# A change to a kernel

A Trainium2 kernel in raw Bass. Each change is traced through the code before it is run; then its result is given, and at the end why.

## The inputs

From the reference program:

~~~python
kernel_name = 'mk_vit_tower_cls_d1_tok_img512_r4_086c2f'
~~~

The reference program's inputs, by name, type and shape:

~~~text
x: float32 [64, 2, 104, 104]
cls_tok: float32 [1, 1, 128]
L0_tok_gamma: float32 [10, 104, 104]
L0_tok_beta: float32 [10, 104, 104]
L0_tok_W: float32 [128, 10, 8, 8]
L0_tok_b: float32 [128]
L0_attn_Wq: float32 [128, 128]
L0_attn_Wk: float32 [128, 128]
L0_attn_Wv: float32 [128, 128]
L0_attn_memory0: float32 [128, 128]
L0_ffn_W: float32 [7, 160, 160]
L0_ffn_b: float32 [7, 160]
~~~

## The kernel

This version passes the check below. Parts that the changes do not touch are left out, as marked.

~~~python
from contextlib import ExitStack
import concourse.bass as bass
from concourse import mybir
F32 = mybir.dt.float32
F32R = mybir.dt.float32r
ALU = mybir.AluOpType
ACT = mybir.ActivationFunctionType
AX = mybir.AxisListType
P = 128
B = 64
E = 128
S = 104
HALF = 4
N = S // (2 * HALF)
PATCHES = N * N
SHIFTS = 5
LR = 0.01
LN_EPS = 1e-5
TOK_EPS = 1e-7
PIXELS = 2 * SHIFTS * S * S
TILES = (PATCHES + 1) // 2
PER_GROUP = 4
GROUPS = (TILES + PER_GROUP - 1) // PER_GROUP
TOKENS = 2 * PER_GROUP
COLS = TOKENS * B
EARLY = 7
LEAD = 2
START = -LEAD * PER_GROUP
CONV_END = 71
ROW_SLOTS = 4
ROW = (N + N + 1) * B
RING = 2 * N
G_SLOTS = 10
VALUE_SLOTS = 6
STATE_SLOTS = 4
H_SLOTS = 4
H2_SLOTS = 4
OUT_SLOTS = 3
PRODUCTS = 3
TERM_ROWS = PRODUCTS * TOKENS * 2
STAT_CHUNKS = [(0, 28), (28, 24), (52, 12), (64, 16), (80, 12), (92, 12)]
STATS = [(0, 4, "mid", 3), (100, 4, "mid", 3), (0, 4, "edge", 2), (100, 4, "edge", 2),
         (4, 48, "edge", 3), (52, 48, "edge", 3)] + [(4 * q, 4, "mid", 5) for q in range(1, 25)]
WQ, WK, WV, MEM, IDENT, SAME, BIAS, OWN = range(8)
def tokens_of(g):
    return range(TOKENS * g, min(TOKENS * g + TOKENS, PATCHES))
def tiles_of(g):
    return range(PER_GROUP * g, min(PER_GROUP * g + PER_GROUP, TILES))
def pieces(g):
    cuts, out = [tokens_of(g)[0], tokens_of(g)[-1] + 1], []
    cuts[1:1] = [t for t in tokens_of(g)[1:] if t % RING == 0]
    for a, z in zip(cuts, cuts[1:]):
        mid = a + (z - a + 1) // 2 if z - a > 4 else z
        out += [(a, mid - a)] + ([(mid, z - mid)] if mid < z else [])
    return out
def conv_items(g):
    return [(g, s, a, n) for s in range(SHIFTS) for a, n in pieces(g)]
LATE_ITEMS = [item for g in range(EARLY, GROUPS) for item in conv_items(g)]
LATE_COST = [n for _, _, _, n in LATE_ITEMS]
def late_item_step(i):
    share = sum(LATE_COST[:i]) / sum(LATE_COST)
    first = 0.14
    if share < first:
        return START + int(share / first * -START)
    return int((share - first) / (1 - first) * CONV_END)
ITEM_STEPS = [late_item_step(i) for i in range(len(LATE_ITEMS))]
GROUP_STEP = {g: max(st for (gi, _, _, _), st in zip(LATE_ITEMS, ITEM_STEPS) if gi == g) for g in range(EARLY, GROUPS)}
def last_group_of_row(r):
    return (N * r + N - 1) // TOKENS
def scale_step(r, s):
    g = last_group_of_row(r - 2)
    if g < EARLY:
        return START
    return 1 + max(st for (gi, si, _, _), st in zip(LATE_ITEMS, ITEM_STEPS) if gi == g and si == s)
EARLY_ROWS = 5
LATE_SCALES = [(r, s, scale_step(r, s)) for r in range(EARLY_ROWS, N) for s in range(SHIFTS)]
def tower(nc, x_rows, x_windows, first_offsets, gamma, beta, weight, smalls, cls_tok, out, parked):
    with ExitStack() as ctx:
        def sb(name, shape, dtype=F32):
            return ctx.enter_context(nc.sbuf_tensor(name, shape, dtype))
        def pb(name):
            return ctx.enter_context(nc.psum_tensor(name, [P, 512], F32))
        def sem(name):
            return ctx.enter_context(nc.semaphore(name))
# ... lines 85 to 91 left out
        g_t = sb("g_t", [P, G_SLOTS, COLS])
# ... lines 93 to 96 left out
        state = sb("state", [P, STATE_SLOTS, 2, E])
# ... lines 98 to 123 left out
        cls_result = sb("cls_result", [P, E])
# ... lines 125 to 127 left out
        rho = sb("rho", [P, TILES + 1])
# ... lines 129 to 132 left out
        ln2_gain = sb("ln2_gain", [P, TILES + 1])
        ln2_shift = sb("ln2_shift", [P, TILES + 1])
# ... lines 135 to 137 left out
        h2 = [spare[:, (H_SLOTS + i) * width:(H_SLOTS + i + 1) * width] for i in range(H2_SLOTS)]
        result = [spare[:, (H_SLOTS + H2_SLOTS + i) * width:(H_SLOTS + H2_SLOTS + i + 1) * width]
                  for i in range(OUT_SLOTS)]
# ... lines 141 to 144 left out
        out_ps = [pb("out0"), pb("out1")]
# ... lines 146 to 157 left out
        stored = [sem(f"stored{i}") for i in range(OUT_SLOTS)]
        cls_stored = sem("cls_stored")
# ... lines 160 to 202 left out
        state_ready = sem("state_ready")
        out_done = sem("out_done")
        h2_ready = sem("h2_ready")
        ln2_stats_ready = sem("ln2_stats_ready")
        ln2_mv_ready = sem("ln2_mv_ready")
        ln2_var_ready = sem("ln2_var_ready")
        ln2_rstd_ready = sem("ln2_rstd_ready")
        ln2_affine_ready = sem("ln2_affine_ready")
        result_ready = sem("result_ready")
        def tile_no(t):
            return t + 2
        def ln2_cols(g):
            return (0 if g == 0 else tiles_of(g)[0] + 1), tiles_of(g)[-1] + 2
        def wait_scaled(eng, s, a, n):
            last = (a + n - 1) // N
            if a // N == 0:
                eng.wait_ge(scaled_first, s + 1)
            if last > 0:
                eng.wait_ge(scaled_rows, SHIFTS * (last - 1) + s + 1)
        def wait_group(eng, g):
            if g < EARLY:
                eng.wait_ge(g_whole, g + 1)
            else:
                eng.wait_ge(g_ready, g + 1)
        def tile_of(buf, slots, t):
            at = (t % PER_GROUP) * E
            return buf[t // PER_GROUP % slots][:, at:at + E]
        def scale_shift(eng, r, s):
            offsets = (r if s < 3 else r - 1) % ROW_SLOTS
            right = N + (s - 1) % 2
            window = rows[:, r % ROW_SLOTS, 0:N] if s == 0 else rows[:, offsets, right:right + N]
            gains = gam[:, s, r * N:r * N + N].unsqueeze(2).to_broadcast([P, N, B])
            at = r % 2 * N
            return eng.tensor_tensor(scaled[:, s, at:at + N], window, gains, ALU.mult)
        block = ctx.enter_context(nc.Block())
        @block.sync
        def _(sp):
            def load_row(r):
                if r >= ROW_SLOTS:
                    sp.wait_ge(scaled_rows, SHIFTS * (r - 3))
                sp.dma_start(rows[:, r % ROW_SLOTS], x_windows[:, r]).then_inc(row_in[r % ROW_SLOTS], 16)
            def load_images(i):
                row, count = STAT_CHUNKS[i]
                sp.dma_start(images[:, row:row + count], x_rows[:, row:row + count]).then_inc(images_in[i], 16)
            def mix(t):
                sp.wait_ge(vr_ready, tile_no(t))
                if t >= 0:
                    sp.dma_start(mixed[0:B, t % VALUE_SLOTS], values[0:B, t % VALUE_SLOTS]).then_inc(
                        mixed_in[t % VALUE_SLOTS], 16)
                if t + 1 < TILES:
                    after = (t + 1) % VALUE_SLOTS
                    sp.dma_start(mixed[B:P, after], values[B:P, t % VALUE_SLOTS]).then_inc(mixed_in[after], 16)
            def store(g):
                sp.wait_ge(result_ready, g + 1)
                count = len(tiles_of(g))
                block_of = result[g % OUT_SLOTS].rearrange("p (k e) -> p k e", e=E)
                for half in range(2 if count > 1 else 1):
                    sp.dma_start(out[:, bass.ds(1 + TOKENS * g + half, count, 2)],
                                 block_of[half * B:half * B + B, 0:count]).then_inc(stored[g % OUT_SLOTS], 16)
            sp.dma_start(gam[:], gamma).then_inc(gamma_in, 16)
            sp.dma_start(rows[:, ROW_SLOTS - 1, N:2 * N + 1], first_offsets).then_inc(first_offsets_in, 16)
            load_row(0)
            sp.dma_start(wt[:], weight).then_inc(weight_in, 16)
            load_images(0)
            load_row(1)
            sp.dma_start(bet[:], beta).then_inc(beta_in, 16)
            load_images(1)
            load_row(2)
            for i in range(2, len(STAT_CHUNKS)):
                load_images(i)
            sp.wait_ge(scaled_first, SHIFTS)
            load_row(3)
            mix(-1)
            for r in range(4, EARLY_ROWS):
                load_row(r)
            next_row = EARLY_ROWS
            for t in range(START, TILES + 2):
                while next_row < N and (next_row - 3 < EARLY_ROWS or scale_step(next_row - 3, SHIFTS - 1) < t):
                    load_row(next_row)
                    next_row += 1
                if 0 <= t + PER_GROUP < TILES:
                    mix(t + PER_GROUP)
                if t % PER_GROUP == 0 and t // PER_GROUP >= 3:
                    g = t // PER_GROUP - 3
                    if g == 0:
                        sp.wait_ge(result_ready, 1)
                        sp.dma_start(out[:, 0], cls_result[B:P]).then_inc(cls_stored, 16)
                    store(g)
            for g in range((TILES + 1) // PER_GROUP - 2, GROUPS):
                store(g)
            for i in range(OUT_SLOTS):
                total = sum(16 * (2 if len(tiles_of(g)) > 1 else 1) for g in range(GROUPS) if g % OUT_SLOTS == i)
                sp.wait_ge(stored[i], total)
            sp.wait_ge(cls_stored, 16)
        @block.tensor
        def _(pe):
            def conv(item):
                g, s, a, n = item
                if s == 0 and a == tokens_of(g)[0] and g >= 2:
                    pe.wait_ge(g_ready, g - 1)
                wait_scaled(pe, s, a, n)
                at, first = (a - tokens_of(g)[0]) * B, s == 0 and a == tokens_of(g)[0]
                last = pe.matmul(conv_ps[g % 2][:, at:at + n * B], wt[:, s], scaled[:, s, a % RING:a % RING + n],
                                 start=first, stop=(g < EARLY and s == SHIFTS - 1), skip_group_check=True)
                if a + n == tokens_of(g)[-1] + 1:
                    last.then_inc(conv_step, 1)
                    if s == SHIFTS - 1 and g >= EARLY:
                        cols = len(tokens_of(g)) * B
                        pe.matmul(conv_ps[g % 2][:, 0:cols], terms[:, g], own_scales[:, 0:cols], start=False, stop=True,
                                  skip_group_check=True).then_inc(group_done, 1)
            def conv_shifts(g, a, z):
                for item in conv_items(g):
                    if a <= item[1] < z:
                        conv(item)
            def late_conv(t, half):
                share = [i for i, st in enumerate(ITEM_STEPS) if st == t]
                mid = (len(share) + 1) // 2
                for i in share[:mid] if half == 0 else share[mid:]:
                    conv(LATE_ITEMS[i])
            def early(g):
                if g > 0:
                    pe.wait_ge(g_whole, g)
                pe.matmul(terms_ps[:, 0:COLS], terms[:, g], own_scales[:], start=True, stop=True).then_inc(early_terms, 1)
            def turn(g):
                wait_group(pe, g)
                if g > 0:
                    pe.wait_ge(h_ready, g)
                for i in range(len(tiles_of(g))):
                    last = pe.transpose(turn_ps[:, i * E:i * E + E], g_t[:, g % G_SLOTS, i * E:i * E + E], small[:, IDENT])
                last.then_inc(turned, 1)
            def vr(t):
                g, at = t // PER_GROUP, (t % PER_GROUP) * E
                pe.wait_ge(low_ready, g + 1)
                pe.wait_ge(vr_ready, tile_no(t) - 1)
                for i, (x, w) in enumerate(((g_low, w_high), (g_high, w_low), (g_high, w_high))):
                    last = pe.matmul(vr_ps[:, 0:2 * E], x[:, g % 2, at:at + E], w[:], start=(i == 0), stop=(i == 2))
                last.then_inc(vr_done, 1)
            def update(t):
                pe.wait_ge(state_ready, tile_no(t) - 1)
                pe.wait_ge(mixed_in[t % VALUE_SLOTS], 32 * (t // VALUE_SLOTS + 1))
                last = pe.matmul(state_ps[:, 0:E], mixed[:, t % VALUE_SLOTS, 0], mixed[:, t % VALUE_SLOTS, 1],
                                 start=False, stop=False, skip_group_check=True)
                if t < TILES - 1:
                    last = pe.matmul(state_ps[:, E:2 * E], values[:, t % VALUE_SLOTS, 0], values[:, t % VALUE_SLOTS, 1],
                                     start=False, stop=False, skip_group_check=True)
                last.then_inc(state_done, 1)
            def read(t):
                pe.wait_ge(state_ready, tile_no(t))
                if t > 0:
                    pe.wait_ge(h2_ready, tile_no(t - 2))
                at = (t % PER_GROUP) * E
                pe.matmul(out_ps[t % 2][:, 0:2 * E], g_t[:, t // PER_GROUP % G_SLOTS, at:at + E],
                          state[:, t % STATE_SLOTS], start=True, stop=True).then_inc(out_done, 1)
            def step(t):
                g, i = t // PER_GROUP, t % PER_GROUP
                if t >= 0:
                    update(t)
                if i == 0 and g + LEAD < GROUPS:
                    turn(g + LEAD)
                late_conv(t, 0)
                if 0 <= t + PER_GROUP < TILES:
                    vr(t + PER_GROUP)
                if i == 1 and g + LEAD + 1 < EARLY:
                    early(g + LEAD + 1)
                late_conv(t, 1)
                if t >= 0:
                    read(t)
            pe.wait_ge(small_in, 16)
            pe.wait_ge(centered, 3)
            pe.matmul(out_ps[0][:, 0:E], wk_c[:], wq_c[:], start=True, stop=True, skip_group_check=True)
            pe.matmul(out_ps[0][:, E:2 * E], center[:], small[:, WV], start=True, stop=True,
                      skip_group_check=True).then_inc(products_done, 1)
            pe.matmul(state_ps[:, 0:E], wq_c[:], small[:, MEM], start=True, stop=False, skip_group_check=True)
            pe.matmul(state_ps[:, E:2 * E], wq_c[:], small[:, MEM], start=False, stop=False, skip_group_check=True)
            pe.wait_ge(weight_in, 16)
            conv_shifts(0, 0, SHIFTS)
            pe.wait_ge(cls_t_ready, 1)
            pe.wait_ge(w_vr_ready, 2)
            pe.matmul(vr_ps[:, 0:2 * E], cls_t[:], w_vr[:], start=True, stop=True).then_inc(vr_done, 1)
            conv_shifts(1, 0, SHIFTS)
            pe.wait_ge(vr_ready, 1)
            pe.matmul(state_ps[:, E:2 * E], values[:, VALUE_SLOTS - 1, 0], values[:, VALUE_SLOTS - 1, 1], start=False,
                      stop=False, skip_group_check=True).then_inc(state_done, 1)
            pe.wait_ge(gamma_in, 16)
            pe.wait_ge(beta_in, 16)
# ... lines 388 to 401 left out
            pe.matmul(out_ps[1][:, 0:E], cls_t[:], state[:, STATE_SLOTS - 1, 1], start=True,
                      stop=True).then_inc(out_done, 1)
            for g in range(3, EARLY - 1):
                conv_shifts(g, 0, SHIFTS)
            conv_shifts(EARLY - 1, 0, 2)
            pe.wait_ge(sums_ready, 2)
            pe.matmul(out_ps[0][:, 2 * E:2 * E + 2], small[:, SAME], sums[:], start=True,
                      stop=True).then_inc(image_sums_done, 1)
            conv_shifts(EARLY - 1, 2, 4)
            pe.wait_ge(scale_cols_ready, 2)
            pe.matmul(out_ps[0][:, 0:B], scale_cols[:], small[:, IDENT, 0:B], start=True,
                      stop=True).then_inc(scale_rows_done, 1)
            conv_shifts(EARLY - 1, 4, SHIFTS)
            pe.wait_ge(own_scales_ready, 1)
# ... lines 416 to 421 left out
        def _(act):
            def group_out(g):
                cols = len(tokens_of(g)) * B
                if g < EARLY:
                    act.wait_ge(conv_step, SHIFTS * (g + 1))
                else:
                    act.wait_ge(group_done, g - EARLY + 1)
                if g >= G_SLOTS:
                    act.wait_ge(out_done, tile_no(tiles_of(g - G_SLOTS)[-1]))
                act.copy(g_t[:, g % G_SLOTS, 0:cols], conv_ps[g % 2][:, 0:cols]).then_inc(g_ready, 1)
            def high(g):
                wait_group(act, g)
                if g >= 2:
                    act.wait_ge(vr_done, tile_no(tiles_of(g - 2)[-1]))
                cols = len(tiles_of(g)) * E
                act.copy(g_high[:, g % 2, 0:cols], g_t[:, g % G_SLOTS, 0:cols]).then_inc(high_ready, 1)
            def rows_out(g):
                act.wait_ge(turned, g + 1)
                if g >= H_SLOTS:
                    act.wait_ge(h2_ready, tile_no(tiles_of(g - H_SLOTS)[-1]))
                cols = len(tiles_of(g)) * E
                act.activation(h[g % H_SLOTS][:, 0:cols], turn_ps[:, 0:cols], ACT.Identity,
                               scale=moments[:, 4:5]).then_inc(h_ready, 1)
            def values_out(t):
                act.wait_ge(vr_done, tile_no(t))
                act.wait_ge(rho_ready, t // PER_GROUP + 2)
                act.activation(values[:, t % VALUE_SLOTS].rearrange("p a e -> p (a e)"), vr_ps[:, 0:2 * E], ACT.Identity,
                               scale=rho[:, t + 1:t + 2]).then_inc(vr_ready, 1)
            def state_out(t):
                act.wait_ge(state_done, tile_no(t))
                act.copy(state[:, t % STATE_SLOTS].rearrange("p a e -> p (a e)"),
                         state_ps[:, 0:2 * E]).then_inc(state_ready, 1)
            def finish(t):
                g = t // PER_GROUP
                act.wait_ge(ln2_affine_ready, g + 1)
                if t == tiles_of(g)[0] and g >= OUT_SLOTS:
                    act.wait_ge(stored[g % OUT_SLOTS], 32 * (g // OUT_SLOTS))
                last = act.activation(tile_of(result, OUT_SLOTS, t), tile_of(h2, H2_SLOTS, t), ACT.Identity,
                                      scale=ln2_gain[:, t + 1:t + 2], bias=ln2_shift[:, t + 1:t + 2])
                if t == tiles_of(g)[-1]:
                    last.then_inc(result_ready, 1)
            def finish_cls():
                act.wait_ge(ln2_affine_ready, 1)
                act.activation(cls_result[:], cls_h2[:], ACT.Identity, scale=ln2_gain[:, 0:1], bias=ln2_shift[:, 0:1])
            def step(t):
                g, i = t // PER_GROUP, t % PER_GROUP
                if t >= 0:
                    state_out(t)
                if i == 0 and g + LEAD < GROUPS:
                    high(g + LEAD)
                if t < 0 and i == 0:
                    rows_out(g + LEAD)
                if 0 <= t + PER_GROUP < TILES:
                    values_out(t + PER_GROUP)
                if t >= 0 and i == 0 and g + LEAD < GROUPS:
                    rows_out(g + LEAD)
                if i == 1 and g >= 2:
                    for k in tiles_of(g - 2)[:2]:
                        finish(k)
                if i >= 2 and g >= 2:
                    finish(tiles_of(g - 2)[i])
                if t == 2 * PER_GROUP - 1:
                    finish_cls()
                for done, st in GROUP_STEP.items():
                    if st == t:
                        group_out(done)
            act.dma_start(small[:], smalls).then_inc(small_in, 16)
            act.dma_start(cls_col[:], cls_tok.rearrange("(e o) -> e o", o=1)).then_inc(cls_in, 16)
            act.dma_start(cls_h[B:P], cls_tok.partition_broadcast(B)).then_inc(cls_in, 16)
            act.wait_ge(zeros_ready, 1)
            act.copy(terms[:], zeros[:].unsqueeze(1).to_broadcast([P, GROUPS, E])).then_inc(terms_zero, 1)
            act.wait_ge(products_done, 1)
            act.copy(w_vr[:, 0:E], out_ps[0][:, 0:E]).then_inc(w_vr_ready, 1)
            act.mul(w_vr[:, E:2 * E], out_ps[0][:, E:2 * E], LR).then_inc(w_vr_ready, 1)
            act.wait_ge(w_vr_ready, 2)
            act.copy(w_high[:], w_vr[:]).then_inc(w_high_ready, 1)
# ... lines 498 to 500 left out
            act.activation(values[:, VALUE_SLOTS - 1].rearrange("p a e -> p (a e)"), vr_ps[:, 0:2 * E], ACT.Identity,
                           scale=rho[:, 0:1]).then_inc(vr_ready, 1)
            group_out(1)
            act.wait_ge(state_done, 1)
            act.copy(state[:, STATE_SLOTS - 1, 1], state_ps[:, E:2 * E]).then_inc(state_ready, 1)
            for blk, ps in enumerate((turn_ps, terms_ps)):
                count = P if blk == 0 else PATCHES - P
# ... lines 508 to 516 left out
            full = PATCHES // TOKENS
            for prod, part in enumerate((0, 0, 1)):
                at, src = prod * 2 * TOKENS, parked[0:full * TOKENS, :, part].rearrange("(g j) k e -> (j k) g e", j=TOKENS)
                act.dma_start(terms[at:at + 2 * TOKENS, 0:full].bitcast(F32), src).then_inc(terms_in, 16)
                act.dma_start(terms[at:at + 2, full].bitcast(F32), parked[full * TOKENS, :, part]).then_inc(terms_in, 16)
            for g in range(2, EARLY):
                group_out(g)
            for t in range(START, TILES):
                step(t)
            for k in range(tiles_of((TILES - 1) // PER_GROUP - 2)[0], TILES):
                finish(k)
        @block.vector
        def _(dve):
            def whole(g):
                dve.wait_ge(early_terms, g + 1)
                dve.wait_ge(g_ready, g + 1)
                dve.tensor_tensor(g_t[:, g % G_SLOTS], terms_ps[:, 0:COLS], g_t[:, g % G_SLOTS],
                                  ALU.add).then_inc(g_whole, 1)
            def ln1_stats_of(g, tiles, last=False):
                dve.wait_ge(h_ready, g + 1)
                for t in tiles:
                    op = dve.bn_stats(ln1_stats[:, t + 1], tile_of(h, H_SLOTS, t))
                if last:
                    op.then_inc(ln1_stats_ready, 1)
            def ln1_moments(g):
                dve.wait_ge(ln1_stats_ready, g + 2)
                for t in tiles_of(g):
                    last = dve.bn_aggr(ln1_mv[:, t + 1], ln1_stats[:, t + 1])
                last.then_inc(ln1_mv_ready, 1)
            def ln1_variance(g):
                a, z = tiles_of(g)[0] + 1, tiles_of(g)[-1] + 2
                dve.wait_ge(ln1_mv_ready, g + 2)
                dve.tensor_scalar(ln1_var[:, a:z], ln1_mv[:, a:z, 1], powers[:, 7:8], moments[:, 3:4], ALU.add,
                                  ALU.mult).then_inc(ln1_var_ready, 1)
            def add_out(t):
                dve.wait_ge(out_done, tile_no(t))
                if t % PER_GROUP == 0 and t // PER_GROUP >= H2_SLOTS:
                    dve.wait_ge(result_ready, t // PER_GROUP - H2_SLOTS + 1)
                for half in range(2):
                    a = half * B
                    last = dve.scalar_tensor_tensor(tile_of(h2, H2_SLOTS, t)[a:a + B],
                                                    out_ps[t % 2][a:a + B, half * E:half * E + E], rho[a:a + B, t + 1:t + 2],
                                                    tile_of(h, H_SLOTS, t)[a:a + B], ALU.mult, ALU.add)
                last.then_inc(h2_ready, 1)
            def ln2_stats_of(t):
                dve.wait_ge(h2_ready, tile_no(t))
                dve.bn_stats(ln2_stats[:, t + 1], tile_of(h2, H2_SLOTS, t)).then_inc(ln2_stats_ready, 1)
            def ln2_moments(g):
                a, z = ln2_cols(g)
                dve.wait_ge(ln2_stats_ready, z)
                for c in range(a, z):
                    last = dve.bn_aggr(ln2_mv[:, c], ln2_stats[:, c])
                last.then_inc(ln2_mv_ready, 1)
            def ln2_variance(g):
                a, z = ln2_cols(g)
                dve.wait_ge(ln2_mv_ready, g + 1)
                dve.tensor_scalar(ln2_var[:, a:z], ln2_mv[:, a:z, 1], LN_EPS, None, ALU.add).then_inc(ln2_var_ready, 1)
            def ln2_affine(g):
                a, z = ln2_cols(g)
                dve.wait_ge(ln2_rstd_ready, g + 1)
                dve.tensor_scalar(ln2_gain[:, a:z], ln2_rstd[:, a:z], 1.0, None, ALU.add)
                dve.scalar_tensor_tensor(ln2_shift[:, a:z], ln2_mv[:, a:z, 0], -1.0, ln2_rstd[:, a:z], ALU.mult,
                                         ALU.mult).then_inc(ln2_affine_ready, 1)
            def step(t):
                g, i = t // PER_GROUP, t % PER_GROUP
                ahead = g + LEAD
                if i == 2 and ahead < GROUPS and len(tiles_of(ahead)) > 1:
                    ln1_stats_of(ahead, tiles_of(ahead)[3:], last=True)
                if 0 < t <= TILES:
                    add_out(t - 1)
                if 1 < t <= TILES:
                    ln2_stats_of(t - 2)
                if i == 1 and ahead < GROUPS:
                    ln1_stats_of(ahead, tiles_of(ahead)[:3], last=len(tiles_of(ahead)) == 1)
                if i == 1 and g >= 1:
                    ln2_moments(g - 1)
                    ln2_variance(g - 1)
                if i == 2 and ahead < GROUPS:
                    ln1_moments(ahead)
                    ln1_variance(ahead)
                if i == 2 and ahead + 1 < EARLY:
                    whole(ahead + 1)
                if i == 3 and g >= 1:
                    ln2_affine(g - 1)
            dve.memset(zeros[:], 0.0).then_inc(zeros_ready, 1)
            dve.memset(cls_t[:], 0.0).then_inc(cls_padded, 1)
            dve.memset(cls_h[0:B], 0.0)
            dve.memset(cls_h2[0:B], 0.0)
            dve.memset(scale_cols[:], 0.0).then_inc(scale_cols_zero, 1)
            dve.memset(ones[:], 1.0)
            dve.memset(powers[:, 7:8], LN_EPS).then_inc(consts_ready, 1)
            dve.wait_ge(small_in, 16)
            for i, w in enumerate((WQ, WK)):
                dve.bn_stats(w_stats[:, i], small[:, w]).then_inc(weight_stats_done, 1)
            dve.tensor_scalar(center[:], small[:, IDENT], -1.0 / E, None, ALU.add).then_inc(centered, 1)
            dve.wait_ge(weight_stats_done, 2)
            for i in range(2):
# ... lines 614 to 623 left out
            dve.wait_ge(ln1_mv_ready, 1)
            dve.tensor_scalar(ln1_var[:, 0:1], ln1_mv[:, 0, 1:2], LN_EPS, None, ALU.add).then_inc(ln1_var_ready, 1)
            dve.wait_ge(gamma_in, 16)
            dve.wait_ge(row_in[0], 16)
# ... lines 628 to 633 left out
            for i, (row, count) in enumerate(STAT_CHUNKS):
# ... lines 635 to 649 left out
                if i == 3:
                    dve.wait_ge(out_done, 1)
                    dve.scalar_tensor_tensor(cls_h2[B:P], out_ps[1][B:P, 0:E], rho[B:P, 0:1], cls_h[B:P], ALU.mult,
                                             ALU.add).then_inc(h2_ready, 1)
            last_stats.then_inc(stats_step, 1)
            dve.wait_ge(h2_ready, 1)
            dve.bn_stats(ln2_stats[:, 0], cls_h2[:]).then_inc(ln2_stats_ready, 1)
            dve.wait_ge(stats_step, 1)
            dve.tensor_tensor(stat_tmp[:, 0], stats[:, :, 1], stat_w[:, 0], ALU.mult)
            dve.tensor_tensor(stat_tmp[:, 2], stats[:, :, 2], stat_w[:, 1], ALU.mult).then_inc(stats_step, 1)
            dve.wait_ge(stats_step, 2)
            dve.tensor_reduce(sums[:, 0:1], stat_tmp[:, 0], AX.X, ALU.add).then_inc(sums_ready, 1)
            dve.tensor_tensor(stat_tmp[:, 1], stat_tmp[:, 0], stats[:, :, 1], ALU.mult).then_inc(stats_step, 1)
            dve.wait_ge(stats_step, 3)
            dve.tensor_tensor(stat_tmp[:, 0], stat_tmp[:, 1], stat_tmp[:, 2], ALU.add).then_inc(stats_step, 1)
            dve.wait_ge(stats_step, 4)
            dve.tensor_reduce(sums[:, 1:2], stat_tmp[:, 0], AX.X, ALU.add).then_inc(sums_ready, 1)
            dve.wait_ge(image_sums_done, 1)
            dve.tensor_scalar(moments[:, 0:2], out_ps[0][:, 2 * E:2 * E + 2], 1.0 / PIXELS, None,
                              ALU.mult).then_inc(stats_step, 1)
            dve.wait_ge(stats_step, 5)
            dve.tensor_tensor(moments[:, 2:3], moments[:, 0:1], moments[:, 0:1], ALU.mult).then_inc(stats_step, 1)
            dve.wait_ge(stats_step, 6)
            dve.scalar_tensor_tensor(moments[:, 3:4], moments[:, 1:2], TOK_EPS, moments[:, 2:3], ALU.add,
                                     ALU.subtract).then_inc(image_var_ready, 1)
            dve.tensor_scalar(moments[:, 6:7], moments[:, 0:1], -1.0, None, ALU.mult).then_inc(stats_step, 1)
            dve.wait_ge(image_power_ready, 1)
            dve.wait_ge(stats_step, 7)
# ... lines 678 to 684 left out
            dve.wait_ge(scale_parts_step, 2)
            dve.tensor_copy(by_row[:, 1], scale_low[:].unsqueeze(1).to_broadcast([P, TOKENS, 2])).then_inc(
                scale_cols_ready, 2)
            dve.wait_ge(scale_rows_done, 1)
            dve.tensor_tensor(own_scales[:].rearrange("p (j b) -> p j b", b=B),
                              out_ps[0][:, 0:B].unsqueeze(1).to_broadcast([P, TOKENS, B]),
                              small[:, OWN, 0:TOKENS].unsqueeze(2).to_broadcast([P, TOKENS, B]),
                              ALU.mult).then_inc(own_scales_ready, 1)
            whole(0)
            for t in range(START, TILES + 1):
                step(t)
            last = GROUPS - 1
            ln2_stats_of(TILES - 1)
            ln2_moments(last)
            ln2_variance(last)
            ln2_affine(last - 1)
            ln2_affine(last)
        @block.gpsimd
        def _(pool):
            def scale(r, s):
                if s == 0:
                    pool.wait_ge(row_in[r % ROW_SLOTS], 16 * (r // ROW_SLOTS + 1))
                if r >= 2:
                    pool.wait_ge(conv_step, SHIFTS * last_group_of_row(r - 2) + s + 1)
                scale_shift(pool, r, s).then_inc(scaled_rows, 1)
            def low(g):
                pool.wait_ge(high_ready, g + 1)
                cols = len(tiles_of(g)) * E
                pool.tensor_tensor(g_low[:, g % 2, 0:cols], g_t[:, g % G_SLOTS, 0:cols], g_high[:, g % 2, 0:cols],
                                   ALU.subtract).then_inc(low_ready, 1)
            def ln1_power(g):
                a, z = tiles_of(g)[0] + 1, tiles_of(g)[-1] + 2
                pool.wait_ge(ln1_var_ready, g + 2)
                pool.tensor_tensor(rho[:, a:z], ln1_var[:, a:z], powers[:, 0:z - a], ALU.pow).then_inc(rho_ready, 1)
            def ln2_power(g):
                a, z = ln2_cols(g)
                pool.wait_ge(ln2_var_ready, g + 1)
                pool.tensor_tensor(ln2_rstd[:, a:z], ln2_var[:, a:z], powers[:, 0:z - a],
                                   ALU.pow).then_inc(ln2_rstd_ready, 1)
            def step(t):
                g, i = t // PER_GROUP, t % PER_GROUP
                if i == 0 and g + LEAD < GROUPS:
                    low(g + LEAD)
                if i == 2 and g >= 1:
                    ln2_power(g - 1)
                if i == 3 and g + LEAD < GROUPS:
                    ln1_power(g + LEAD)
                for r, s, st in LATE_SCALES:
                    if st == t:
                        scale(r, s)
            pool.memset(powers[:, 0:6], -0.5)
            pool.memset(powers[:, 6:7], 0.5).then_inc(consts_ready, 1)
            for a, z in ((0, 2), (2, 4), (4, 6), (6, len(STATS))):
                _, n_rows, cols, w = STATS[a]
                count = n_rows * (S - 2 * HALF if cols == "mid" else 2 * HALF)
                pool.memset(stat_w[:, 0, 2 * a:2 * z], float(w * count // 2))
                last = pool.memset(stat_w[:, 1, 2 * a:2 * z], float(w))
            last.then_inc(consts_ready, 1)
            pool.wait_ge(consts_ready, 3)
            pool.wait_ge(ln1_var_ready, 1)
            pool.tensor_tensor(rho[:, 0:1], ln1_var[:, 0:1], powers[:, 0:1], ALU.pow).then_inc(rho_ready, 1)
            pool.wait_ge(gamma_in, 16)
            for r in range(1, EARLY_ROWS):
                for s in range(SHIFTS):
                    if r == EARLY_ROWS - 1 and s == 2:
                        pool.wait_ge(image_var_ready, 1)
                        pool.tensor_tensor(moments[:, 4:6], moments[:, 3:4].to_broadcast([P, 2]), powers[:, 5:7],
                                           ALU.pow).then_inc(image_power_ready, 1)
                    scale(r, s)
            for t in range(START, TILES + 1):
                step(t)
            ln2_power(GROUPS - 2)
            ln2_power(GROUPS - 1)
def kernel(x, cls_tok, L0_tok_gamma, L0_tok_beta, L0_tok_W, L0_tok_b, L0_attn_Wq, L0_attn_Wk, L0_attn_Wv,
           L0_attn_memory0, L0_ffn_W, L0_ffn_b):
    import numpy as np
    import concourse.bacc as bacc
    from concourse.bass_utils import run_bass_kernel_spmd
    def windows(a):
        m = a.shape[0]
        a = a.reshape(m, 2, N, 2, HALF, N, 2, HALF)
        return a.transpose(3, 6, 1, 4, 7, 0, 2, 5).reshape(P, m, N, N)
    x, gamma, beta, w = (np.asarray(a) for a in (x, L0_tok_gamma, L0_tok_beta, L0_tok_W))
    patches = windows(x).transpose(0, 2, 3, 1)
    offsets = np.zeros((P, N + 1, N + 1, B), np.float32)
    for a in range(2):
        for b in range(2):
            q, src = 32 * (2 * a + b), 32 * (2 * (1 - a) + (1 - b))
            offsets[q:q + 32, 1 - a:1 - a + N, 1 - b:1 - b + N] = patches[src:src + 32]
    smalls = np.zeros((P, 8, E), np.float32)
    smalls[:, WQ], smalls[:, WK] = np.asarray(L0_attn_Wq), np.asarray(L0_attn_Wk)
    smalls[:, WV], smalls[:, MEM] = np.asarray(L0_attn_Wv).T, np.asarray(L0_attn_memory0).T
    smalls[:, IDENT] = np.eye(P)
    smalls[:, SAME] = np.kron(np.eye(B), np.ones((2, 1)))[:, list(range(B)) * 2]
    smalls[0, BIAS] = np.asarray(L0_tok_b)
    smalls[0:TERM_ROWS, OWN, 0:TOKENS] = np.tile(np.repeat(np.eye(TOKENS), 2, axis=0), (PRODUCTS, 1))
    arrays = {
        "x_rows": x.reshape(P, S, S),
        "x_windows": np.concatenate([patches, offsets[:, 1:]], axis=2),
        "first_offsets": offsets[:, 0],
        "gamma": windows(gamma.reshape(SHIFTS, 2, S, S)).reshape(P, SHIFTS, PATCHES),
        "beta": windows(beta.reshape(SHIFTS, 2, S, S)).reshape(P, SHIFTS, PATCHES),
        "weight": w.reshape(E, SHIFTS, 2, 2, HALF, 2, HALF).transpose(3, 5, 2, 4, 6, 1, 0).reshape(P, SHIFTS, E),
        "smalls": smalls,
        "cls_tok": np.asarray(cls_tok).reshape(E),
    }
    nc = bacc.Bacc("TRN2", target_bir_lowering=False, num_devices=1)
    in_map, args = {}, []
    for name, a in arrays.items():
        in_map[name] = np.ascontiguousarray(a)
        args.append(nc.dram_tensor(name, in_map[name].shape, F32, kind="ExternalInput").ap())
    args.append(nc.dram_tensor("out", (B, PATCHES + 1, E), F32, kind="ExternalOutput").ap())
    args.append(nc.dram_tensor("parked", (PATCHES, 2, 2, E), F32, kind="Internal").ap())
    tower(nc, *args)
    return run_bass_kernel_spmd(nc, [in_map], core_ids=[0]).results[0]["out"]
~~~

## The check

Each version is built for the chip and then run in the instruction-level simulator with its race detector on. The run must end, and the outputs must be finite and agree with the reference within bounds. A version can fail by a data race, a semaphore race, a deadlock, NaN or inf, wrong values, a read of memory that it has not written, or a refusal by the build. The simulator fills memory that was never written with NaN and refuses most reads of bytes that still belong to an earlier tile. The race detector takes semaphore waits and drains, with what follows from them, as order. Queue order serves between TensorE's matmuls and transposes, except in the row-tile case below; on another engine it does not order a compute instruction's write after an earlier compute instruction's read, whatever the distance. It also counts as data races, when nothing orders them, two engines on one PSUM bank and 32-partition quadrant, reads included; two matmuls from different row tiles of one tiling mode into one bank and quadrant; and two Pool instructions in which different Q7 cores both read or both write the same 16 partitions, the cores being counted from each operand's start partition. A wait on an engine's compute instruction covers its earlier compute instructions. Most reads of SBUF or PSUM bytes last written under another tensor's name are refused, padding included.

## Change 1, to the kernel above

~~~diff
--- before.py
+++ after.py
@@ -32,9 +32,9 @@
 RING = 2 * N
 G_SLOTS = 10
 VALUE_SLOTS = 6
-STATE_SLOTS = 4
+STATE_SLOTS = 9
 H_SLOTS = 4
-H2_SLOTS = 4
+H2_SLOTS = 3
 OUT_SLOTS = 3
 PRODUCTS = 3
 TERM_ROWS = PRODUCTS * TOKENS * 2
@@ -72,6 +72,27 @@
     if g < EARLY:
         return START
     return 1 + max(st for (gi, si, _, _), st in zip(LATE_ITEMS, ITEM_STEPS) if gi == g and si == s)
+PAIRS_FROM = TILES - 9
+def read_batch(t):
+    if t == TILES - 1:
+        return range(t, t + 1)
+    if t >= PAIRS_FROM:
+        return range(t - 1, t + 1) if (t - PAIRS_FROM) % 2 else range(0)
+    return range(t - PER_GROUP + 1, t + 1) if t % PER_GROUP == PER_GROUP - 1 else range(0)
+BATCHES = [read_batch(t) for t in range(TILES) if len(read_batch(t))]
+def batch_of(t):
+    return next(b for b, tiles in enumerate(BATCHES) if t in tiles)
+def add_step(t):
+    if t == TILES - 1:
+        return t + 1
+    return t + 2 if t >= PAIRS_FROM else t + PER_GROUP
+SECOND_LAST = GROUPS - 2
+def moments_step(g):
+    return add_step(tiles_of(g)[-1]) + 1
+def affine_step(g):
+    return moments_step(g) + (2 if tiles_of(g)[-1] < PAIRS_FROM else 1)
+def finish_step(t):
+    return affine_step(t // PER_GROUP) + (1, 1, 3, 4)[t % PER_GROUP]
 EARLY_ROWS = 5
 LATE_SCALES = [(r, s, scale_step(r, s)) for r in range(EARLY_ROWS, N) for s in range(SHIFTS)]
 def tower(nc, x_rows, x_windows, first_offsets, gamma, beta, weight, smalls, cls_tok, out, parked):
@@ -209,6 +230,7 @@
         ln2_rstd_ready = sem("ln2_rstd_ready")
         ln2_affine_ready = sem("ln2_affine_ready")
         result_ready = sem("result_ready")
+        second_last_ready = sem("second_last_ready")
         def tile_no(t):
             return t + 2
         def ln2_cols(g):
@@ -253,7 +275,10 @@
                     after = (t + 1) % VALUE_SLOTS
                     sp.dma_start(mixed[B:P, after], values[B:P, t % VALUE_SLOTS]).then_inc(mixed_in[after], 16)
             def store(g):
-                sp.wait_ge(result_ready, g + 1)
+                if g == SECOND_LAST:
+                    sp.wait_ge(second_last_ready, 1)
+                else:
+                    sp.wait_ge(result_ready, g + 1 if g < SECOND_LAST else g)
                 count = len(tiles_of(g))
                 block_of = result[g % OUT_SLOTS].rearrange("p (k e) -> p k e", e=E)
                 for half in range(2 if count > 1 else 1):
@@ -282,14 +307,15 @@
                     next_row += 1
                 if 0 <= t + PER_GROUP < TILES:
                     mix(t + PER_GROUP)
-                if t % PER_GROUP == 0 and t // PER_GROUP >= 3:
-                    g = t // PER_GROUP - 3
-                    if g == 0:
-                        sp.wait_ge(result_ready, 1)
-                        sp.dma_start(out[:, 0], cls_result[B:P]).then_inc(cls_stored, 16)
+                for g in range(GROUPS):
+                    if finish_step(tiles_of(g)[-1]) + 1 == t:
+                        if g == 0:
+                            sp.wait_ge(result_ready, 1)
+                            sp.dma_start(out[:, 0], cls_result[B:P]).then_inc(cls_stored, 16)
+                        store(g)
+            for g in range(GROUPS):
+                if finish_step(tiles_of(g)[-1]) + 1 >= TILES + 2:
                     store(g)
-            for g in range((TILES + 1) // PER_GROUP - 2, GROUPS):
-                store(g)
             for i in range(OUT_SLOTS):
                 total = sum(16 * (2 if len(tiles_of(g)) > 1 else 1) for g in range(GROUPS) if g % OUT_SLOTS == i)
                 sp.wait_ge(stored[i], total)
@@ -348,11 +374,16 @@
                 last.then_inc(state_done, 1)
             def read(t):
                 pe.wait_ge(state_ready, tile_no(t))
-                if t > 0:
-                    pe.wait_ge(h2_ready, tile_no(t - 2))
-                at = (t % PER_GROUP) * E
-                pe.matmul(out_ps[t % 2][:, 0:2 * E], g_t[:, t // PER_GROUP % G_SLOTS, at:at + E],
-                          state[:, t % STATE_SLOTS], start=True, stop=True).then_inc(out_done, 1)
+                b, at = batch_of(t), (t % PER_GROUP) * E
+                if t == BATCHES[b][0] and b > 0:
+                    pe.wait_ge(h2_ready, tile_no(BATCHES[b - 2][-1] if b > 1 else -1))
+                for half in range(2 if t < TILES - 1 else 1):
+                    a = half * B
+                    last = pe.matmul(out_ps[b % 2][a:a + B, at:at + E],
+                                     g_t[:, t // PER_GROUP % G_SLOTS, at + a:at + a + B], state[:, t % STATE_SLOTS, half],
+                                     start=True, stop=True, skip_group_check=True)
+                if t == BATCHES[b][-1]:
+                    last.then_inc(out_done, len(BATCHES[b]))
             def step(t):
                 g, i = t // PER_GROUP, t % PER_GROUP
                 if t >= 0:
@@ -366,7 +397,8 @@
                     early(g + LEAD + 1)
                 late_conv(t, 1)
                 if t >= 0:
-                    read(t)
+                    for k in read_batch(t):
+                        read(k)
             pe.wait_ge(small_in, 16)
             pe.wait_ge(centered, 3)
             pe.matmul(out_ps[0][:, 0:E], wk_c[:], wq_c[:], start=True, stop=True, skip_group_check=True)
@@ -475,13 +507,11 @@
                     values_out(t + PER_GROUP)
                 if t >= 0 and i == 0 and g + LEAD < GROUPS:
                     rows_out(g + LEAD)
-                if i == 1 and g >= 2:
-                    for k in tiles_of(g - 2)[:2]:
+                if t == finish_step(0):
+                    finish_cls()
+                for k in range(TILES):
+                    if finish_step(k) == t and k // PER_GROUP != SECOND_LAST:
                         finish(k)
-                if i >= 2 and g >= 2:
-                    finish(tiles_of(g - 2)[i])
-                if t == 2 * PER_GROUP - 1:
-                    finish_cls()
                 for done, st in GROUP_STEP.items():
                     if st == t:
                         group_out(done)
@@ -523,8 +553,9 @@
                 group_out(g)
             for t in range(START, TILES):
                 step(t)
-            for k in range(tiles_of((TILES - 1) // PER_GROUP - 2)[0], TILES):
-                finish(k)
+            for k in range(TILES):
+                if finish_step(k) >= TILES and k // PER_GROUP != SECOND_LAST:
+                    finish(k)
         @block.vector
         def _(dve):
             def whole(g):
@@ -549,15 +580,13 @@
                 dve.tensor_scalar(ln1_var[:, a:z], ln1_mv[:, a:z, 1], powers[:, 7:8], moments[:, 3:4], ALU.add,
                                   ALU.mult).then_inc(ln1_var_ready, 1)
             def add_out(t):
-                dve.wait_ge(out_done, tile_no(t))
-                if t % PER_GROUP == 0 and t // PER_GROUP >= H2_SLOTS:
-                    dve.wait_ge(result_ready, t // PER_GROUP - H2_SLOTS + 1)
-                for half in range(2):
-                    a = half * B
-                    last = dve.scalar_tensor_tensor(tile_of(h2, H2_SLOTS, t)[a:a + B],
-                                                    out_ps[t % 2][a:a + B, half * E:half * E + E], rho[a:a + B, t + 1:t + 2],
-                                                    tile_of(h, H_SLOTS, t)[a:a + B], ALU.mult, ALU.add)
-                last.then_inc(h2_ready, 1)
+                g, at, a = t // PER_GROUP, (t % PER_GROUP) * E, P if t < TILES - 1 else B
+                bank = out_ps[batch_of(t) % 2]
+                dve.wait_ge(out_done, tile_no(BATCHES[batch_of(t)][-1]))
+                if t % PER_GROUP == 0 and g >= H2_SLOTS:
+                    dve.wait_ge(result_ready, g - H2_SLOTS + 1)
+                dve.scalar_tensor_tensor(tile_of(h2, H2_SLOTS, t)[0:a], bank[0:a, at:at + E], rho[0:a, t + 1:t + 2],
+                                         tile_of(h, H_SLOTS, t)[0:a], ALU.mult, ALU.add).then_inc(h2_ready, 1)
             def ln2_stats_of(t):
                 dve.wait_ge(h2_ready, tile_no(t))
                 dve.bn_stats(ln2_stats[:, t + 1], tile_of(h2, H2_SLOTS, t)).then_inc(ln2_stats_ready, 1)
@@ -582,22 +611,26 @@
                 ahead = g + LEAD
                 if i == 2 and ahead < GROUPS and len(tiles_of(ahead)) > 1:
                     ln1_stats_of(ahead, tiles_of(ahead)[3:], last=True)
-                if 0 < t <= TILES:
-                    add_out(t - 1)
-                if 1 < t <= TILES:
-                    ln2_stats_of(t - 2)
+                for k in range(TILES):
+                    if add_step(k) == t - 1:
+                        ln2_stats_of(k)
+                for k in range(TILES):
+                    if add_step(k) == t:
+                        add_out(k)
                 if i == 1 and ahead < GROUPS:
                     ln1_stats_of(ahead, tiles_of(ahead)[:3], last=len(tiles_of(ahead)) == 1)
-                if i == 1 and g >= 1:
-                    ln2_moments(g - 1)
-                    ln2_variance(g - 1)
+                for k in range(GROUPS):
+                    if moments_step(k) == t:
+                        ln2_moments(k)
+                        ln2_variance(k)
                 if i == 2 and ahead < GROUPS:
                     ln1_moments(ahead)
                     ln1_variance(ahead)
                 if i == 2 and ahead + 1 < EARLY:
                     whole(ahead + 1)
-                if i == 3 and g >= 1:
-                    ln2_affine(g - 1)
+                for k in range(GROUPS):
+                    if affine_step(k) == t:
+                        ln2_affine(k)
             dve.memset(zeros[:], 0.0).then_inc(zeros_ready, 1)
             dve.memset(cls_t[:], 0.0).then_inc(cls_padded, 1)
             dve.memset(cls_h[0:B], 0.0)
@@ -691,14 +724,14 @@
                               small[:, OWN, 0:TOKENS].unsqueeze(2).to_broadcast([P, TOKENS, B]),
                               ALU.mult).then_inc(own_scales_ready, 1)
             whole(0)
-            for t in range(START, TILES + 1):
+            for t in range(START, affine_step(GROUPS - 1) + 1):
                 step(t)
-            last = GROUPS - 1
-            ln2_stats_of(TILES - 1)
-            ln2_moments(last)
-            ln2_variance(last)
-            ln2_affine(last - 1)
-            ln2_affine(last)
+            dve.wait_ge(ln2_affine_ready, SECOND_LAST + 1)
+            dve.wait_ge(stored[SECOND_LAST % OUT_SLOTS], 32 * (SECOND_LAST // OUT_SLOTS))
+            for t in tiles_of(SECOND_LAST):
+                last = dve.tensor_scalar(tile_of(result, OUT_SLOTS, t), tile_of(h2, H2_SLOTS, t), ln2_gain[:, t + 1:t + 2],
+                                         ln2_shift[:, t + 1:t + 2], ALU.mult, ALU.add)
+            last.then_inc(second_last_ready, 1)
         @block.gpsimd
         def _(pool):
             def scale(r, s):
@@ -725,8 +758,9 @@
                 g, i = t // PER_GROUP, t % PER_GROUP
                 if i == 0 and g + LEAD < GROUPS:
                     low(g + LEAD)
-                if i == 2 and g >= 1:
-                    ln2_power(g - 1)
+                for k in range(GROUPS):
+                    if affine_step(k) - 1 == t:
+                        ln2_power(k)
                 if i == 3 and g + LEAD < GROUPS:
                     ln1_power(g + LEAD)
                 for r, s, st in LATE_SCALES:
@@ -751,10 +785,8 @@
                         pool.tensor_tensor(moments[:, 4:6], moments[:, 3:4].to_broadcast([P, 2]), powers[:, 5:7],
                                            ALU.pow).then_inc(image_power_ready, 1)
                     scale(r, s)
-            for t in range(START, TILES + 1):
+            for t in range(START, affine_step(GROUPS - 1)):
                 step(t)
-            ln2_power(GROUPS - 2)
-            ln2_power(GROUPS - 1)
 def kernel(x, cls_tok, L0_tok_gamma, L0_tok_beta, L0_tok_W, L0_tok_b, L0_attn_Wq, L0_attn_Wk, L0_attn_Wv,
            L0_attn_memory0, L0_ffn_W, L0_ffn_b):
     import numpy as np
~~~

### Trace

**Step 1. The hunks, in order.**
- Constants: `STATE_SLOTS` 4→9, `H2_SLOTS` 4→3. These touch `state`, the number of `h2` slots, and the offsets of `result` in `spare`.
- New schedule helpers: `PAIRS_FROM`, `read_batch`, `BATCHES`, `batch_of`, `add_step`, `moments_step`, `affine_step`, `finish_step`.
- New semaphore `second_last_ready`.
- SP: `store` waits differently for group 20, and the stores move to `finish_step + 1`.
- PE: `read` writes two 64-row halves into columns `at` of `out_ps[b % 2]`. `out_done` rises by the batch length.
- PE `step`: reads run in batches.
- ACT: finishes are placed by `finish_step`, skipping group 20, and the tail changes.
- DVE: `add_out` becomes one operation over 128 rows (64 for the last tile). Stats now come before adds, moments and affine are placed by step, and the tail finishes group 20.
- Pool: `ln2_power` sits at `affine_step - 1`, and the loop length changes.

**Step 2. Numbers.** `N` = 104 // 8 = 13, `PATCHES` = 169, `TILES` = 85, `GROUPS` = 22, with group 21 holding only tile 84. `PAIRS_FROM` = 76 and `SECOND_LAST` = 20. Batches 0 to 18 are fours covering tiles 0..75. Batches 19 to 22 are 76-77, 78-79, 80-81 and 82-83. Batch 23 is tile 84.

**Step 3. State slots.** Tile t is read no later than step t+3, and slot t % 9 is rewritten by `state_out(t+9)`. That copy waits for `state_done` from `update(t+9)`, which PE issues after the read, and matmuls complete in program order. The preamble's cls state is in slot 8, first rewritten at t = 8. The order holds. The added `state` space is 5 × 256 × 4 = 5120 bytes per partition. The allocation of `spare` is left out, so no total can be formed.

**Step 4. Are the new matmuls legal?** `g_t[..., at + a:at + a + B]` is a stationary operand of 128 rows and 64 columns. The moving operand has 128 columns, and the output starts at partition 0 or 64. Every K is 128, so only column tiles differ, not row tiles. Four tiles fill 4 × 128 × 4 = 2048 bytes, one bank. As the Trainium skill's page on PSUM states, `first_mm` clears bits and not data over the bank and the written quadrants. Each output region here takes one matmul with no accumulation, so earlier tiles of the batch keep their values. The half-to-row mapping matches the old diagonal blocks: rows 0..63 with state half 0, rows 64..127 with half 1.

**Step 5. First trips.** The cls addition leaves `h2_ready` = 1. Batch 0 is read at step 3 and raises `out_done` from 1 to 5. `add_out(0)` at step 4 waits for `tile_no(3)` = 5, which is met. Tiles 0..3 are added at steps 4..7. Batch 1 at step 7 uses `out_ps[1]` after `h2_ready >= 1`, the cls read. Batch 2 at step 11 waits for `tile_no(3)` = 5, so bank 0 has been drained by then.

**Step 6. A middle trip, group g.** Adds run at 4g+4..4g+7, moments at 4g+8, power at 4g+9, affine at 4g+10, finishes at 4g+11, 11, 13, 14, and the store at 4g+15. With three `h2` slots, `add_out(4g)` waits for `result_ready >= g - 2`, whose finish falls at 4(g-3)+14 = 4g+2. That is earlier in the schedule, so it can be met. `rows_out(g)` at step 4g-8 waits for the add of the last tile of group g-4, at step 4g-9. The `result` slot is stored at 4g+3, ahead of its reuse at 4g+11. No cycle appears here.

**Step 7. The switch from fours to pairs.** Does the add order stay ascending? `return t + 2 if t >= PAIRS_FROM else t + PER_GROUP` gives:
- 72→76, 73→77, 74→78, 75→79
- 76→78, 77→79, 78→80

DVE therefore issues the adds as ..., 73, then in step 78 tiles 74 and 76, then in step 79 tiles 75 and 77. Tile 76 is added before tile 75.

**Step 8. What do the counts mean then?** `h2_ready` is one counter. It gets 1 from cls and 1 from each `add_out`. `tile_no(t)` = t+2 means cls plus tiles 0..t. At the end of step 78 the adds done are 0..74 (75 of them) and 76, giving 1 + 76 = 77.

**Step 9. DVE step 79.** The body runs the stats loop first: `if add_step(k) == t - 1: ln2_stats_of(k)`. With t - 1 = 78 this takes k = 74 and k = 76.
- `ln2_stats_of(74)` waits for 76, and 77 is enough.
- `ln2_stats_of(76)` issues `dve.wait_ge(h2_ready, tile_no(t))` with value 78. The semaphore stands at 77.

The missing increment belongs to `add_out(75)`, which sits in the next loop of the same step on the same queue, behind the wait. Could another engine supply it? The only printed increments of `h2_ready` are the cls operation and `add_out`, both on DVE. The wait on step 79's i = 3 has no add of that step before it, since the add loop comes after the stats loop. The wait is never met.

**Step 10. Reach of the stall.** Nothing on DVE passes this point, so tiles 75 and 77 onward are never added. PE's batch 21 at step 81 waits for `tile_no(77)` = 79 and also stops. Stores for the last groups and SP's final `stored` waits are never satisfied.

**Step 11. PE's wait at the same place.** Batch 20 (tiles 78, 79) at step 79 waits for `tile_no(75)` = 77. The add of tile 76 supplies that value although tile 75 has not been read from `out_ps[0]`. This would be a write against an unread bank, but the conflicting `add_out(75)` never issues because DVE is stopped ahead of it.

**Step 12. Remaining places.** The SP store for group 21 waits for `result_ready >= 21`: ACT gives 20 for groups 0..19 and one for group 21. Group 20 uses `second_last_ready`. These counts fit. The last tile's rows 64..127 of `h2` slot 0 hold group 18's values, written under the same tensor, so its `bn_stats` would read written bytes.

**Step 13. Weighing.** The out-of-order add breaks the counter's meaning, and the self-wait for 78 at a count of 77 is certain on every schedule. The bank reuse of step 11 needs an access that the stall prevents. The forecast is a deadlock at DVE step 79.

Verdict before the run: it deadlocks (chance of passing: 3 in 100).

### Result

The version deadlocked.

~~~text
DeadlockException: Deadlock detected!
simulate(): machine quiescent with 40 timeline(s) still parked — deadlock:
  core 0 I-2116: parked on SemWait { wait: SyncWait { sync_type: semaphore, id: 173, ant_name: Some("h2_ready"), wait_mode: sem_ge_imm, wait_value: Some(79), wait_reg: None }, receive_overhead_ns: 29 }
  core 0 I-2936: parked on SemWait { wait: SyncWait { sync_type: semaphore, id: 170, ant_name: Some("state_done"), wait_mode: sem_ge_imm, wait_value: Some(84), wait_reg: None }, receive_overhead_ns: 8 }
  core 0 I-3875: parked on SemWait { wait: SyncWait { sync_type: semaphore, id: 173, ant_name: Some("h2_ready"), wait_mode: sem_ge_imm, wait_value: Some(78), wait_reg: None }, receive_overhead_ns: 7 }
[cut]
~~~

## Trying a fix

Step 9 found this: the printed `h2_ready` wait for 78 is `ln2_stats_of(76)`. The wait for 79 matches `read(80)` at PE step 81, and `state_done` 84 matches `state_out(82)` behind it; the list is cut. Repairing `add_step` restores ascending adds, hence every count.

~~~diff
--- before.py
+++ after.py
@@ -86,5 +86,5 @@
     if t == TILES - 1:
         return t + 1
-    return t + 2 if t >= PAIRS_FROM else t + PER_GROUP
+    return t + 2 if t >= PAIRS_FROM else min(t + PER_GROUP, PAIRS_FROM + 2)
 SECOND_LAST = GROUPS - 2
 def moments_step(g):
~~~

Tiles 74, 75 and 76 are now added in that order at step 78, so the count is 78 before `ln2_stats_of(76)`, and the wait for 77 on bank 0 again covers tile 75. Group 18 moves one step earlier: moments 79, power 80, affine 81, last finish 85, store 86, all in ascending group order. The new risk is a race in the tail that the stall hid; its printed waits appear complete. Chance of passing: 88 in 100.

The patched version passed the check.

The check passed, so the one changed line removes the deadlock and the tail behind it ran clean; no chip ran it. The patch cures: only the add of tile 75 moves, from step 79 to 78, and its statistics and group 18's later work from moments on follow one step earlier. Spreading 75 and 76 over two steps is given up. Moving the stats loop behind the adds would free the wait but leave `h2_ready` counting tile 76 before 75.

## Why change 1 failed

The deciding rule comes from the code: one counter read as "tiles 0..t" needs its increments in tile order, and a queue cannot pass its own unmet wait. Before the change every tile was added one step after its own, by `add_out(t - 1)`, and its statistics came a step later still, so both held. A chip would hang too: the Trainium skill's page on debugging hangs lists unsatisfiable semaphore waits as a cause.

The trace in hindsight. The forecast before the run was right. Steps 7 to 9 decide the case and hold. The message shows the wait for 78; it does not print the count. Step 10's wait for 79 is also in the message.

Step 3 left the space total open because the allocation of `spare` is left out; the program was built and ran, so space was not refused. The second fault in step 11, batch 20 being let into `out_ps[0]` by a count of 77 that included tile 76, is absent from the patched version: with ascending adds, 77 means that tiles 0..75 are added. In the failed run PE parked at the wait for 79, behind batch 20, so batch 20 had been issued; the stall held back only the read of tile 75, not the write over it.

To carry over. When a change gives different tiles different delays and one counter stands for "all tiles up to t", list the issue steps across the switch from one delay to the other. Check, for every count that is waited on, that the increments up to it come from the tiles it stands for, and that no wait on the incrementing queue precedes the increment it needs.
